# A change to a kernel

A Trainium2 kernel in raw Bass. Each change is traced through the code before it is run; then its result is given, and at the end why.

## The inputs

From the reference program:

~~~python
kernel_name = 'mk_conv_attn_hybrid_d2_conv_nchw256_r4_ddac19'
~~~

The reference program's inputs, by name, type and shape:

~~~text
x: float32 [4, 64, 56, 56]
L0_conv_w1c: float32 [32, 64]
L0_conv_b1c: float32 [32]
L0_conv_w2c: float32 [32, 64]
L0_conv_b2c: float32 [32]
L0_conv_w3c: float32 [64, 64]
L0_conv_b3c: float32 [64]
L0_conv_bn1_g: float32 [32]
L0_conv_bn1_b: float32 [32]
L0_conv_bn1_m: float32 [32]
L0_conv_bn1_v: float32 [32]
L0_conv_cw1: float32 [32, 32]
L0_conv_bn2_g: float32 [32]
L0_conv_bn2_b: float32 [32]
L0_conv_bn2_m: float32 [32]
L0_conv_bn2_v: float32 [32]
L0_conv_cw2: float32 [8, 32]
L0_conv_cw2_b: float32 [8]
L1_attn_att_w: float32 [192]
L1_attn_z_w: float32 [64, 128]
L1_attn_z_b: float32 [64]
L1_attn_r_w: float32 [64, 128]
L1_attn_r_b: float32 [64]
L1_attn_f_w: float32 [64, 128]
L1_attn_f_b: float32 [64]
L1_ffn_Wg: float32 [64, 8]
L1_ffn_bg: float32 [8]
L1_ffn_W1: float32 [8, 64, 256]
L1_ffn_b1: float32 [8, 256]
L1_ffn_W2: float32 [8, 256, 64]
L1_ffn_b2: float32 [8, 64]
~~~

## The kernel

This version passes the check below. Parts that the changes do not touch are left out, as marked.

~~~python
from contextlib import ExitStack
import numpy as np
import concourse.bass as bass
from concourse import mybir
F32 = mybir.dt.float32
F16 = mybir.dt.float16
ALU = mybir.AluOpType
ACT = mybir.ActivationFunctionType
AX = mybir.AxisListType
B, C, H, W = 4, 64, 56, 56
PIX = H * W
PAIRS = B // 2
K, PAD = 7, 3
# ... lines 14 to 16 left out
NQ = 4
ROWS = 8
CH = ROWS * W
NCH = H // ROWS
STEPS = 2 * K
# ... lines 22 to 25 left out
BANK = 512
EPS = 1e-5
def taps(j):
    return j // 2, NQ * (j % 2), NQ if j % 2 == 0 else K - NQ
# ... lines 30 to 42 left out
def conv_prepare(nc, x, consts, tok_c, cst, tok, x1, x2p, x3st):
    with ExitStack() as ctx:
        def sb(name, shape, dt=F32):
            return ctx.enter_context(nc.sbuf_tensor(name, shape, dt))
# ... lines 47 to 57 left out
        half = sb("cp_half", [128, 2])
# ... lines 59 to 83 left out
        with nc.Block() as block:
# ... lines 85 to 93 left out
            def _(pool):
                pool.wait_ge(var_ready, 1)
                pool.tensor_tensor(bnv[:, :], bnv[:, :], half[:, :], ALU.pow).then_inc(rstd_ready, 1)
                pool.wait_ge(var_ready, 2)
                pool.tensor_tensor(rstd[:, :], var[:, :], half[:, :], ALU.pow).then_inc(rstd_ready, 1)
            @block.vector
            def _(v):
# ... lines 101 to 106 left out
                v.tensor_copy(half[:, 0:1], vec("mhalf"))
                v.tensor_copy(half[:, 1:2], vec("mhalf"))
# ... lines 109 to 139 left out
                    v.tensor_scalar(xn[:, t, :], xin[:, t, :], gm[:, t, 0:1], rstd[:, t:t + 1],
                                    ALU.subtract, ALU.mult).then_inc(xn_ready, 1)
                x2v = x2p[:, :].rearrange("p (r c) -> p r c", c=WP)
                x3v = x3st[:, :, 0:PADDED].rearrange("p s (r c) -> p s r c", c=WP)
                LATE = PAD + (NCH - 1) * ROWS
                def sides(first, last):
                    for d in range(PAD):
                        for a, b in ((d, 2 * PAD - d), (WP - 1 - d, WP - 1 - 2 * PAD + d)):
                            v.tensor_copy(x2v[:, first:last, a], x2v[:, first:last, b])
                            ins = v.tensor_copy(x3v[:, :, first:last, a], x3v[:, :, first:last, b])
                    return ins
                v.memset(x3st[:, :, PADDED:STAGE], 0.0)
                v.wait_ge(evac_done, 4 * (NCH - 1))
                link(sides(PAD, LATE))
                for d in range(PAD):
                    v.tensor_copy(x2v[:, d, :], x2v[:, 2 * PAD - d, :])
                    v.tensor_copy(x3v[:, :, d, :], x3v[:, :, 2 * PAD - d, :])
                v.wait_ge(evac_done, 4 * NCH)
                link(sides(LATE, PAD + H))
                for d in range(PAD):
                    v.tensor_copy(x2v[:, HP - 1 - d, :], x2v[:, HP - 1 - 2 * PAD + d, :])
                    v.tensor_copy(x3v[:, :, HP - 1 - d, :], x3v[:, :, HP - 1 - 2 * PAD + d, :])
            @block.scalar
            def _(act):
                act.dma_start(cst[:, :], consts).then_inc(c_in, 16)
                act.wait_ge(c_in, 16)
                act.activation(first[:, :], vec("b1"), ACT.Identity, bias=vec("b2"))
                act.wait_ge(bn_ready, 1)
                x2v = x2p[:, :].rearrange("p (r c) -> p r c", c=WP)
                for k in range(NCH):
                    act.wait_ge(conv_done, k + 1)
                    ps = psx[:, k % 2, :, 0:CH]
                    rows = slice(PAD + k * ROWS, PAD + (k + 1) * ROWS)
                    act.activation(x1[:, k * CH:(k + 1) * CH], ps[:, 0, :], ACT.Identity,
                                   bias=tmp[:, 2:3], scale=tmp[:, 0:1]).then_inc(evac_done, 1)
                    act.activation(x2v[:, rows, PAD:PAD + W], ps[:, 1, :].rearrange("p (r c) -> p r c", c=W),
                                   ACT.Identity, bias=tmp[:, 3:4], scale=tmp[:, 0:1]).then_inc(evac_done, 1)
                    for s in range(2):
                        x3v = x3st[:, s, 0:PADDED].rearrange("p (r c) -> p r c", c=WP)
                        act.activation(x3v[:, rows, PAD:PAD + W],
                                       ps[:, 2 + s, :].rearrange("p (r c) -> p r c", c=W), ACT.Identity,
                                       bias=vec("b3b" if s else "b3a")).then_inc(evac_done, 1)
            @block.tensor
            def _(pe):
                def keep_running(times):
                    for _ in range(times):
                        pe.matmul(psx[:, 1, 3, 0:CH], mat("ident"), cst[:, 0:CH], start=True, stop=True)
                pe.wait_ge(c_in, 16)
                pe.wait_ge(bn_ready, 1)
                pe.transpose(psx[:, 1, 0, 0:128], cwt[:, :], mat("ident")).then_inc(cw_turned, 1)
                keep_running(6)
                pe.wait_ge(moments, 1)
                pe.matmul(psx[:, 0, 0, 0:4], mat("pair_mean"), mom[:, :, :].rearrange("p t m -> p (t m)"),
                          start=True, stop=True).then_inc(grouped, 1)
                keep_running(3)
                for k in range(NCH):
                    if k == 1:
                        pe.wait_ge(cw_copied, 1)
                    if k >= 2:
                        pe.wait_ge(evac_done, 4 * (k - 1))
                    for o, name, i in ((0, "w1", 0), (1, "w2", 0), (2, "w3", 0), (3, "w3", PAIRS)):
                        for t in range(PAIRS):
                            if k == 0 and o == 0:
                                pe.wait_ge(xn_ready, t + 1)
                            part = slice(64 * t, 64 * t + 64)
                            ins = pe.matmul(psx[part, k % 2, o, 0:CH], mat(name, i + t)[:, part],
                                            xn[:, t, k * CH:(k + 1) * CH], start=True, stop=True,
                                            tile_position=(0, 64 * t))
                    ins.then_inc(conv_done, 1)
def conv_main(nc, x, cst, front, win, x3st, x3_dram, x3_sent, conv_out, tres_in, early_added, cout, rden_q):
    with ExitStack() as ctx:
        def sb(name, shape, dt=F32):
            return ctx.enter_context(nc.sbuf_tensor(name, shape, dt))
        def psum(name, shape):
            return ctx.enter_context(nc.psum_tensor(name, shape, F32))
        def sem(name):
            return ctx.enter_context(nc.semaphore(name))
        QCH = CH // NQ
        EXT = QCH // 2
        ND, RING = 3, 18
# ... lines 220 to 226 stand in the diff
        rden = sb("cm_rden", [128, CH])
        ps_hid = psum("cm_ps_hid", [128, B, BANK])
        ps_lg = psum("cm_ps_lg", [128, BANK])
        ps_acc = psum("cm_ps_acc", [128, 2, BANK])
        ps_ev = psum("cm_ps_ev", [128, BANK])
        sub_done = sem("cm_sub_done")
        relu_done = sem("cm_relu_done")
        hid_done = sem("cm_hid_done")
        hrelu_done = sem("cm_hrelu_done")
        logit_done = sem("cm_logit_done")
        logit_out = sem("cm_logit_out")
        run_done = sem("cm_run_done")
        rot_done = sem("cm_rot_done")
        top_done = sem("cm_top_done")
        shift_done = sem("cm_shift_done")
        ev_done = sem("cm_ev_done")
        ext_done = sem("cm_ext_done")
        win_in = [sem(f"cm_win_in{a}") for a in range(2)]
        prod_done = sem("cm_prod_done")
        acc_done = sem("cm_acc_done")
        acc_out = sem("cm_acc_out")
        rden_done = sem("cm_rden_done")
        rden_placed = sem("cm_rden_placed")
        wide_done = sem("cm_wide_done")
        wide_out = sem("cm_wide_out")
        out_done = sem("cm_out_done")
        out_sent = sem("cm_out_sent")
        lanes_done = sem("cm_lanes_done")
        flat_ev_done = sem("cm_flat_ev_done")
        pool_prod_done = sem("cm_pool_prod_done")
        N = NCH * STEPS
        SHIFT_D, SUM_D = 17, 18
        LAST = STEPS - 1
        FIRST_TURN, SECOND_TURN = LAST + 2, LAST + 3
        OUT_D, WIDE_D, MUL_D = LAST + SUM_D + 1, LAST + SUM_D + 2, LAST + SUM_D + 3
        TURNS = range(-1, N - STEPS + MUL_D + 1)
        def mat(name, n=128):
            a = CONV_COLS[name][0]
            return cst[:, a:a + n]
        def vec(name):
            a = CONV_COLS["vec"][0] + VEC[name]
            return cst[:, a:a + 1]
# ... lines 269 to 297 stand in the diff
            return win[:, c % 2, 4 * hs:4 * hs + 4, dy * WP:(dy + ROWS) * WP] \
                .rearrange("p s (r c) -> p s r c", c=WP)[:, :, :, x0:x0 + W]
        def lane_bias(s):
            return vec("cw2b" if taps(s % STEPS)[2] == NQ else "cw2b3")
        tres, xa = tokens_of_front(front), second_window(win)
        with nc.Block() as block:
            @block.sync
            def _(sp):
                def fetch(t, cut, arrived):
                    sp.dma_start(tres[:, t, cut], conv_out[2 * t:2 * t + 2].rearrange("b c n -> (b c) n")[:, cut]) \
                        .then_inc(arrived, 16)
                for b in range(B):
                    dst = bass.AP(tensor=x3_dram.tensor, offset=b * NH * SP * STAGE,
                                  ap=[[STAGE, 4], [SP * STAGE, NH], [4 * STAGE, 2], [1, STAGE]])
                    sp.dma_start(dst, x3st[32 * b:32 * b + 32, :, :]).then_inc(x3_sent, 16)
                sp.wait_ge(x3_sent, 64)
                for i in range(NCH + 2):
                    if i < NCH:
                        if i >= 2:
                            sp.wait_ge(prod_done, (i - 1) * 2 * STEPS)
                        for b in range(B):
                            src = bass.AP(tensor=x3_dram.tensor, offset=b * NH * SP * STAGE + i * (ROWS * WP),
                                          ap=[[1, NQ], [SP * STAGE, NH], [STAGE, SP], [1, WIN]])
                            sp.dma_start(win[32 * b:32 * b + 32, i % 2, :, :], src).then_inc(win_in[i % 2], 16)
                    if 2 <= i < NCH + 1:
                        c = i - 2
                        sp.wait_ge(out_done, c + 1)
                        for r in range(4):
                            dst = bass.AP(tensor=conv_out.tensor, offset=r * PIX + c * CH,
                                          ap=[[C * PIX, B], [SP * PIX, NH], [4 * PIX, 2], [1, CH]])
                            sp.dma_start(dst, cout[32 * r:32 * r + 32, :, :]).then_inc(out_sent, 16)
                        sp.wait_ge(out_sent, (c + 1) * 64)
# ... lines 330 to 336 stand in the diff
                                .then_inc(tres_in[t], 16)
            @block.gpsimd
            def _(pool):
                def sub(s):
                    c, k = divmod(s, STEPS)
                    dy, x0, n = taps(k)
                    if s >= ND:
                        pool.wait_ge(hid_done, s - ND + 1)
                    a = bass.AP(tensor=front, offset=c * CH, ap=[[PIX + PADDED, 128], [0, n], [1, CH]])
                    b = bass.AP(tensor=front, offset=c * (ROWS * WP) + PIX + dy * WP + x0,
                                ap=[[PIX + PADDED, 128], [1, n], [WP, ROWS], [1, W]])
                    pool.tensor_tensor(diff[:, s % ND, 0:n, :].rearrange("p n (r c) -> p n r c", c=W),
                                       a.rearrange("p n (r c) -> p n r c", c=W), b, ALU.subtract).then_inc(sub_done, 1)
                def shift(s):
                    c, k = divmod(s, STEPS)
                    if k == 0:
                        pool.wait_ge(top_done, 2 * c + 2)
                    pool.tensor_tensor(lg[:, s % RING, :], lg[:, s % RING, :], topb[:, :],
                                       ALU.subtract).then_inc(shift_done, 1)
                def product(s, hs):
                    c = s // STEPS
                    pool.wait_ge(win_in[c % 2], 64 * (c // 2 + 1))
                    pool.wait_ge(flat_ev_done, pool_halves(s, hs))
                    halves_free(pool, s, hs)
                    ev = lg[:, s % RING, :].unsqueeze(1).broadcast_to([128, 4, CH])
                    pool.tensor_tensor(halves_of(s)[:, hs, :, 0:CH].rearrange("p s (r c) -> p s r c", c=W),
                                       ev.rearrange("p s (r c) -> p s r c", c=W), window_of(s, hs),
                                       ALU.mult).then_inc(pool_prod_done, 1)
# ... lines 365 to 374 stand in the diff
                pool.tensor_tensor(tres[:, 0, early], tres[:, 0, early], xa[:, 0, early],
                                   ALU.add).then_inc(early_added, 1)
            @block.vector
            def _(v):
                def running(s):
                    c, k = divmod(s, STEPS)
                    v.wait_ge(logit_out, s + 1)
                    if k == 0:
                        if c >= 2:
                            v.wait_ge(rot_done, 2 * (c - 1))
                        v.tensor_scalar(top[:, c % 2, :], ps_lg[:, 0:CH], lane_bias(s), None,
                                        ALU.add).then_inc(run_done, 1)
                    else:
                        v.wait_ge(run_done, s)
                        v.scalar_tensor_tensor(out=top[:, c % 2, :], in0=ps_lg[:, 0:CH], scalar=lane_bias(s),
                                               in1=top[:, c % 2, :], op0=ALU.add, op1=ALU.max).then_inc(run_done, 1)
                def across(c, turn):
                    v.wait_ge(rot_done, 2 * c + turn + 1)
                    if turn == 1 and c >= 1:
                        v.wait_ge(shift_done, c * STEPS)
                    v.tensor_tensor(topb[:, :] if turn else top[:, c % 2, :], ps_lg[:, 0:CH], top[:, c % 2, :],
                                    ALU.max).then_inc(top_done, 1)
                def product(s, hs):
                    c, k = divmod(s, STEPS)
                    if by_pool(s, hs):
                        return
                    if k == 0 and hs == 0:
                        v.wait_ge(win_in[c % 2], 64 * (c // 2 + 1))
                    v.wait_ge(ev_done, s + 1)
                    halves_free(v, s, hs)
                    ev = wide_ev(s).unsqueeze(1).broadcast_to([128, 4, CH])
                    v.tensor_tensor(halves_of(s)[:, hs, :, 0:CH].rearrange("p s (r c) -> p s r c", c=W),
                                    ev.rearrange("p s (r c) -> p s r c", c=W), window_of(s, hs),
                                    ALU.mult).then_inc(prod_done, 1)
                v.memset(hid[96:128, 1, :, :], 0.0).then_inc(lanes_done, 1)
                v.memset(rden_d[:, :, :], 0.0).then_inc(lanes_done, 1)
                for T in TURNS:
                    c = chunk_at(T, MUL_D)
                    if c is not None:
                        v.wait_ge(wide_out, c + 1)
                        v.tensor_tensor(cout[:, :, :], cout[:, :, :],
                                        rden[:, :].unsqueeze(1).broadcast_to([128, 2, CH]),
                                        ALU.mult).then_inc(out_done, 1)
                    c = chunk_at(T, WIDE_D)
                    if c is not None:
                        v.wait_ge(acc_out, c + 1)
                        v.reciprocal(rden_q[:, :, :], rden_q[:, :, :]).then_inc(rden_done, 1)
                    if step_at(T, 2) is not None:
                        running(T - 2)
                    if step_at(T, SUM_D) is not None:
# ... lines 425 to 434 stand in the diff
                    n = taps(s % STEPS)[2]
                    act.wait_ge(sub_done, s + 1)
                    act.activation(diff[:, s % ND, 0:n, :], diff[:, s % ND, 0:n, :], ACT.Relu).then_inc(relu_done, 1)
                def hidden(s):
                    n = 32 * taps(s % STEPS)[2]
                    act.wait_ge(hid_done, s + 1)
                    if s >= 2:
                        act.wait_ge(logit_done, s - 1)
                    act.activation(hid[0:n, s % 2, :, :], ps_hid[0:n, :, 0:CH], ACT.Relu,
                                   bias=vec("t2")[0:n]).then_inc(hrelu_done, 1)
                def logits(s):
                    act.wait_ge(logit_done, s + 1)
                    act.activation(lg[:, s % RING, :], ps_lg[:, 0:CH], ACT.Identity,
# ... lines 448 to 456 stand in the diff
                    halves_free(act, s, 1)
                    act.activation(halves_of(s)[:, :, :, CH:CH + EXT],
                                   lg[:, s % RING, :].rearrange("p (r h n) -> p h r n", h=2, n=EXT),
                                   ACT.Exp).then_inc(ext_done, 1)
                    if by_pool(s, 0) or by_pool(s, 1):
                        act.wait_ge(ext_done, s + 1)
                        act.activation(lg[:, s % RING, :], lg[:, s % RING, :], ACT.Exp).then_inc(flat_ev_done, 1)
                def sums_out(c):
                    act.wait_ge(acc_done, (c + 1) * 2 * STEPS)
                    if c >= 1:
                        act.wait_ge(out_sent, c * 64)
                    act.copy(rden_q[:, :, :], ps_acc[:, :, CH:CH + EXT])
                    act.copy(cout[:, :, :], ps_acc[:, :, 0:CH]).then_inc(acc_out, 1)
                def place(c):
                    act.wait_ge(rden_done, c + 1)
                    if c == 0:
                        act.wait_ge(lanes_done, 2)
                    else:
                        act.wait_ge(wide_done, c)
                    for q in range(NQ):
                        part = slice(32 * q, 32 * q + 32)
                        ins = act.copy(rden_d[part, q, :], rden_q[part, :, :].rearrange("p h n -> p (h n)"))
                    ins.then_inc(rden_placed, 1)
                def widened(c):
                    act.wait_ge(wide_done, c + 1)
                    if c >= 1:
                        act.wait_ge(out_done, c)
                    act.copy(rden[:, :], ps_lg[:, 0:CH]).then_inc(wide_out, 1)
                for T in TURNS:
                    if step_at(T, SUM_D) is not None:
                        exp_wide(T - SUM_D)
                    if step_at(T, -1) is not None:
                        front_relu(T + 1)
                    c = chunk_at(T, WIDE_D)
                    if c is not None:
                        place(c)
                    if step_at(T, SUM_D) is not None:
                        exp_ext(T - SUM_D)
                    if step_at(T, 0) is not None:
                        hidden(T)
                    if c is not None:
                        widened(c)
                    c = chunk_at(T, OUT_D)
                    if c is not None:
                        sums_out(c)
                    if step_at(T, 1) is not None:
                        logits(T - 1)
            @block.tensor
            def _(pe):
                def hidden(s):
                    n = taps(s % STEPS)[2]
                    if s >= 1:
                        pe.wait_ge(hrelu_done, s)
                    pe.wait_ge(relu_done, s + 1)
                    for q in range(n):
                        for b in range(B):
                            rows = slice(32 * b, 32 * b + 32)
                            ins = pe.matmul(ps_hid[32 * q:32 * q + 32, b, 0:CH], mat("cw1")[rows, 32 * b:32 * b + 32],
                                            diff[rows, s % ND, q, :], start=True, stop=True,
                                            tile_position=(32 * b, 32 * q))
                    ins.then_inc(hid_done, 1)
                def logits(s):
                    c, k = divmod(s, STEPS)
                    pe.wait_ge(hrelu_done, s + 1)
                    if s >= 1:
                        pe.wait_ge(run_done, s)
                    if k < 2 and c >= 1:
                        pe.wait_ge(top_done, 2 * (c - 1) + k + 1)
                    if s == 1:
                        pe.wait_ge(lanes_done, 1)
                    for b in range(B):
                        ins = pe.matmul(ps_lg[32 * b:32 * b + 32, 0:CH], mat("cw2", 32), hid[:, s % 2, b, :],
                                        start=True, stop=True, tile_position=(0, 32 * b))
                    ins.then_inc(logit_done, 1)
                def rotate(c, turn):
                    pe.wait_ge(run_done, min(N, (c + 1) * STEPS + turn))
                    if turn == 1:
                        pe.wait_ge(top_done, 2 * c + 1)
                    pe.matmul(ps_lg[:, 0:CH], mat("rot1" if turn else "rot2"), top[:, c % 2, :], start=True,
                              stop=True).then_inc(rot_done, 1)
                def widen(c, T):
                    pe.wait_ge(run_done, min(N, T - 1))
                    pe.wait_ge(rden_placed, c + 1)
                    pe.matmul(ps_lg[:, 0:CH], mat("tap_sum_all"), rden_d[:, :, :].rearrange("p q n -> p (q n)"),
                              start=True, stop=True).then_inc(wide_done, 1)
                    pe.wait_ge(wide_out, c + 1)
                def sums(s, hs):
                    c, k = divmod(s, STEPS)
                    if hs == 0:
                        if k == 0 and c >= 1:
                            pe.wait_ge(acc_out, c)
                        pe.wait_ge(ext_done, s + 1)
                    if by_pool(s, hs):
                        pe.wait_ge(pool_prod_done, pool_halves(s, hs))
                    else:
                        pe.wait_ge(prod_done, vector_halves(s, hs))
                    for r in range(4):
                        ins = pe.matmul(ps_acc[32 * r:32 * r + 32, hs, 0:CH + EXT], mat("tap_in", 32),
                                        halves_of(s)[:, hs, r, :], start=(k == 0), stop=(k == STEPS - 1),
                                        tile_position=(0, 32 * r))
                    ins.then_inc(acc_done, 1)
                for T in TURNS:
                    if step_at(T, 0) is not None:
                        hidden(T)
                    if step_at(T, SUM_D + 1) is not None:
# ... lines 562 to 568 stand in the diff
                        widen(c, T)
                    if step_at(T, 1) is not None:
# ... lines 571 to 576 stand in the diff
GROUP = 4
NG = -(-NT // GROUP)
E, HID = 8, 256
HT = E * HID // 128
EP = E // 2
BACK = 13
TOK_COLS, TOK_N = columns([
    ("ident", 128), ("centre", 128), ("drop", 128), ("wx", 3 * 128), ("wa", 3 * C), ("den", 128), ("fold", C), ("tap_sum_all", 128), ("tvec", 12)])
FFN_COLS, FFN_N = columns([
    ("w1", E * HID), ("w2", HT * C), ("b1", HT), ("b2", EP), ("wg", 2 * E), ("bg", 2 * E), ("rank", 2 * E),
    ("spread", 2 * EP * 128)])
TVEC = {n: i for i, n in enumerate(["keep", "one", "wa", "wb", "wc", "bz", "br", "bf"])}
def tokens_of_front(front):
    return front[:, 0:PAIRS * PIX].rearrange("p (t n) -> p t n", t=PAIRS)
def second_window(win):
    return win[:, 1, :, :].rearrange("p s n -> p (s n)")[:, 0:PAIRS * PIX].rearrange("p (t n) -> p t n", t=PAIRS)
def columns_of(k):
    return slice(k * CH, (k + 1) * CH) if isinstance(k, int) else bass.ds(k * CH, CH)
def tile_tokens(n):
    return TT if n < NT - 1 else LAST
def group_tiles(g):
    return range(GROUP * g, min(NT, GROUP * (g + 1)))
def attention(nc, tok, tres, xa, xhat, xT, xs, vh, vl, wa, attn, early_added, tres_in, t1_dram, in_t, rden_dram,
              conv_out, cout, rden_q):
    with ExitStack() as ctx:
        def sb(name, shape, dt=F32):
            return ctx.enter_context(nc.sbuf_tensor(name, shape, dt))
        def psum(name, shape):
            return ctx.enter_context(nc.psum_tensor(name, shape, F32))
        def sem(name):
            return ctx.enter_context(nc.semaphore(name))
        QT = 4
        HALF_KEYS = (NT - 1) // 2 * TT
        KEYS = HALF_KEYS // 4
        LOW = HALF_KEYS + LAST
        END = slice(HALF_KEYS, LOW)
        STRETCH = 96
        PARTS = 8
        MAXIMA = NT * PARTS
        SPREAD, SPREAD_LOW = 16 * 6, 16 * 3
        BLOCK_AT, INVERT_AT = 1, 13
        RB, TURN_BANK, PROJECT_BANK = 3, 1, 2
        BACK_AFTER = 3
        DP, DN = 16, CH // 16
        NP = 3
        prob = sb("at_prob", [128, NP, 2, CH])
        prob_last = sb("at_prob_last", [128, CH])
        mpart = sb("at_mpart", [TT, NT, PARTS])
        mtop = sb("at_mtop", [TT, QT])
        mrow = sb("at_mrow", [QT, TT], F16)
        proj = sb("at_proj", [128, 2 * C])
        proj_first = sb("at_proj_first", [128, 2 * C])
        ones_row = sb("at_ones_row", [2, STRETCH], F16)
        vbias = sb("at_vbias", [128, 1])
        rden = sb("at_rden", [128, CH])
        halves = sb("at_halves", [DP, 2, DN])
        den = sb("at_den", [DP, DN])
        var = sb("at_var", [128, PAIRS, 2 * NT])
        rstd = sb("at_rstd", [128, PAIRS, 2 * NT])
        mhalf = sb("at_mhalf", [128, 2 * NT])
        flat = attn[:, :, :].rearrange("p b n -> p (b n)")
        sq = flat[:, 0:NT * 128].rearrange("p (n c) -> p n c", c=128)
        hi = [attn[:, B - PAIRS + t, :].bitcast(F16)[:, 0:PIX] for t in range(PAIRS)]
        lo = [attn[:, B - PAIRS + t, :].bitcast(F16)[:, PIX:2 * PIX] for t in range(PAIRS)]
        stage = flat[:, 0:2 * CH].rearrange("p (a n) -> p a n", a=2)
        moved_half = flat[:, 2 * CH:4 * CH].rearrange("p (a n) -> p a n", a=2)
        ps_s = psum("at_ps_s", [128, 2, 2, BANK])
        ps_m = psum("at_ps_m", [128, RB, BANK])
        ps_a = psum("at_ps_a", [128, BANK])
        SL = (NT + 1) // 2
        LAG = 2
        folded = sem("at_folded")
        proj_set = sem("at_proj_set")
        ones_set = sem("at_ones_set")
        added = sem("at_added")
        lanes_zero = sem("at_lanes_zero")
        lanes_inverted = sem("at_lanes_inverted")
        lanes_placed = sem("at_lanes_placed")
        widened = sem("at_widened")
        last_out = sem("at_last_out")
# ... lines 657 to 706 left out
        def steps(eng, body):
            assert NCH % 2 == 1
            for b in range(B):
                body(b, 0, b * NCH, b % 2)
                body(b, 1, b * NCH + 1, (b + 1) % 2)
                with eng.Fori(0, (NCH - 3) // 2) as pair:
# ... lines 713 to 754 left out
        def group_columns(g):
            tiles = group_tiles(g)
            return slice(tiles[0] * TT, tiles[0] * TT + sum(tile_tokens(n) for n in tiles))
        def first_bank(k):
            return ps_s[:, k % 4 // 2, k % 2, 0:CH]
        with nc.Block() as block:
            @block.sync
            def _(sp):
# ... lines 763 to 777 left out
                def stack(t):
# ... lines 779 to 789 left out
                    for i in range(2):
                        b = 2 * t + i
                        for half in range(2):
                            keys = slice(half * HALF_KEYS, (half + 1) * HALF_KEYS)
                            sp.dma_start(xs[64 * half:64 * half + C - 1, b, 0:HALF_KEYS],
# ... lines 795 to 798 left out
                        for half in range(2):
                            keys = slice(half * HALF_KEYS, (half + 1) * HALF_KEYS)
                            sp.dma_start(xs[64 * half:64 * half + 64, b, LOW:PIX],
# ... lines 802 to 869 left out
            def _(pe):
# ... lines 871 to 873 left out
                def turn(t, g):
# ... lines 875 to 885 left out
                def turn_back(t, g):
# ... lines 887 to 889 left out
                    elif g >= 2:
# ... lines 891 to 904 left out
                def rough_scores(b, q, i, j):
                    e = rough_range(b, q)[j]
                    a, part = divmod(e, PARTS)
                    kb, half = divmod(part, 2)
                    if j >= RB:
                        pe.wait_ge(rough_max, b * MAXIMA + e - RB + 1)
                    elif j == TURN_BANK and i > 0:
                        pe.wait_ge(top_half, i)
                    elif j == PROJECT_BANK and i > 0 and before(b, q, 1)[0] < B - 1:
                        pe.wait_ge(vl_done, i + NCH)
                    w = query_rows(a)
                    rows = slice(64 * half, 64 * half + 64)
                    queries = vh[rows, b, a * TT:a * TT + w]
                    n = rough_columns(e)
                    pe.matmul(ps_m[0:w, j % RB, 0:n], queries, xs[rows, b, kb * KEYS:kb * KEYS + n], start=True, stop=True,
                              tile_position=(64 * half, 0)).then_inc(rough_done, 1)
                def scores(m, k, n, par, s, part):
# ... lines 922 to 924 left out
                    if s == SL - 1:
                        half = vl if part else vh
                        ins = pe.matmul(bank[0:LAST, 0, :], xs[:, m, END], half[:, m, columns_of(k)],
                                        start=(part == 0), stop=(part == 1))
                    else:
                        for h, half in enumerate((vh, vl)):
                            for a in range(2):
                                rows = slice(64 * a, 64 * a + 64)
                                at = part * LOW + s * TT
                                ins = pe.matmul(bank[:, a, :], xs[rows, m, at:at + TT], half[rows, m, columns_of(k)],
# ... lines 935 to 937 left out
                def sums(m, n, s, a):
                    if a == 0:
                        if s == 0 and isinstance(n, int) and n == 0:
                            pe.wait_ge(prob_zero, 1)
                        elif s == 0:
# ... lines 943 to 957 left out
                for g in range(NG + 2):
                    if g < NG - 2:
                        turn(0, g)
# ... lines 961 to 967 left out
                    if NG - 2 <= g < NG:
                        turn(0, g)
# ... lines 970 to 978 left out
                def body(b, q, i, par):
# ... lines 980 to 990 left out
                    for s in range(SL):
# ... lines 992 to 997 left out
                        elif attend and s == 1 and i > 1:
# ... lines 999 to 1010 left out
                        if not attend:
                            if s == 0:
                                pe.wait_ge(vl_done, NCH)
                            if s < NG:
                                turn(1, s)
# ... lines 1016 to 1030 left out
            def _(act):
# ... lines 1032 to 1039 left out
                def body(b, q, i, par):
# ... lines 1041 to 1043 left out
                    for s in range(SL):
                        if s == BLOCK_AT and step not in ((0, 0), (0, 1)):
                            block_out(i - 2, par)
                        if step != (0, 0):
# ... lines 1048 to 1051 left out
                            elif NP <= s < SL - 1:
                                act.wait_ge(sum_done, n * SL + s - NP + 1)
                            elif s < NP and step != (0, 1):
# ... lines 1055 to 1091 left out
                width = CH // NQ
                for lane in range(NQ):
# ... lines 1094 to 1228 left out
def gates_and_experts(nc, tok, ffn_c, wa, xhat, xT, attn, tres, in_t, t1_dram, rden_dram, total, out):
    with ExitStack() as ctx:
        def sb(name, shape, dt=F32):
            return ctx.enter_context(nc.sbuf_tensor(name, shape, dt))
# ... lines 1233 to 1358 left out
        def tokens_of(g):
            tiles = group_tiles(g)
            return tiles[0] * TT, sum(tile_tokens(n) for n in tiles)
        def order(ep):
            return [((2 * ep + a) * 2 + h, a, h) for h in range(2) for a in range(2)]
        def units(eng, body):
            for u in range(2 * NCH):
                body(*divmod(u, NCH), u, divmod(u - 1, NCH) if u else None)
            for b in range(2, B):
                body(b, 0, b * NCH, (b - 1, NCH - 1))
                with eng.Fori(0, NCH // 2) as pair:
# ... lines 1370 to 1372 left out
        with nc.Block() as block:
# ... lines 1374 to 1405 left out
            def _(pe):
                def gate_input(n):
# ... lines 1408 to 1410 left out
                    elif n == 3 * PLAIN:
                        pe.wait_ge(w_out, NG)
                    elif n >= 4 and n < 3 * PLAIN:
# ... lines 1414 to 1432 left out
                def turn(t, g):
# ... lines 1434 to 1439 left out
                    elif g >= 2:
# ... lines 1441 to 1446 left out
                def turn_back(t, g):
# ... lines 1448 to 1450 left out
                    elif g >= 1:
                        pe.wait_ge(back_out, t * NG + g)
                    elif t > 0:
# ... lines 1454 to 1476 left out
                for i in range(FRONT):
# ... lines 1478 to 1483 left out
                    if 0 <= i - TURN_D < NG:
                        turn(0, i - TURN_D)
# ... lines 1486 to 1491 left out
                def aside(u, p):
# ... lines 1493 to 1498 left out
                    if u in (SECOND_AT, SECOND_AT + 1) and p % 2 == 0 and 4 * (u - SECOND_AT) + p // 2 < NG:
                        turn(1, 4 * (u - SECOND_AT) + p // 2)
# ... lines 1501 to 1507 left out
                def outer(j, b, k, u, before):
# ... lines 1509 to 1513 left out
                    elif j % HP2 == 0 and mixed(b, k) and ep == 1:
                        pe.wait_ge(part_done, u * EP)
                        pe.wait_ge(w_out, 2 * NG)
                    elif j % HP2 == 0:
# ... lines 1518 to 1533 left out
                def body(b, k, u, before):
# ... lines 1535 to 1547 left out
                    for ep in range(EP):
# ... lines 1549 to 1555 left out
                        elif before:
                            weights(*before, u - 1, EP - 1)
                        for j in group:
                            if ep > 0:
                                outer(j - HP2, b, k, u, before)
                            elif before:
# ... lines 1562 to 1580 left out
            def _(act):
                def tanh(t, k, j):
# ... lines 1583 to 1586 left out
                    elif j == 0 and t == 1 and k == EARLY:
# ... lines 1588 to 1874 left out
def token_constants(w):
# ... lines 1876 to 1911 left out
    for i in range(2):
        for e in range(E):
            for half in (0, 32):
                m[half + i * E + e, i, e // 2, e % 2, :] = 1.0
# ... lines 1916 to 1927 left out
def build(nc, x, conv_c, tok_c, ffn_c, out):
# ... lines 1929 to 1932 left out
    with ExitStack() as whole:
        def sb(name, shape):
            return whole.enter_context(nc.sbuf_tensor(name, shape, F32))
# ... lines 1936 to 1942 left out
        rden_q = sb("rden_q", [128, 2, CH // NQ // 2])
# ... lines 1944 to 1955 left out
        with nc.sbuf_tensor("attn", [128, B, PIX], F32) as attn:
            with nc.sbuf_tensor("vh", [128, B, PIX], F16) as vh, nc.sbuf_tensor("vl", [128, B, PIX], F16) as vl:
# ... lines 1958 to 1961 left out
def conv_constants(w):
# ... lines 1963 to 1991 left out
    lanes = [(b, q, h) for b in range(B) for q in range(NQ) for h in range(NH)]
    put("tap_in", np.array([[float(p == (b, p[1], h)) for b in range(B) for h in range(NH)] for p in lanes], f))
    for turn in (1, 2):
        put(f"rot{turn}", np.array([[float(p == (b, (q + turn) % NQ, h)) for b, q, h in lanes] for p in lanes], f))
# ... lines 1996 to 2003 left out
    rows["cw2b3"] = np.where(np.array([q for b, q, h in lanes]) < NQ - 1, rows["cw2b"], f(-1.0e30))
# ... lines 2005 to 2022 left out
~~~

## The check

Each version is built for the chip and then run in the instruction-level simulator with its race detector on. The run must end, and the outputs must be finite and agree with the reference within bounds. A version can fail by a data race, a semaphore race, a deadlock, NaN or inf, wrong values, a read of memory that it has not written, or a refusal by the build. The simulator fills memory that was never written with NaN and refuses most reads of bytes that still belong to an earlier tile. The race detector takes semaphore waits and drains, with what follows from them, as order. Queue order serves between TensorE's matmuls and transposes, except in the row-tile case below; on another engine it does not order a compute instruction's write after an earlier compute instruction's read, whatever the distance. It also counts as data races, when nothing orders them, two engines on one PSUM bank and 32-partition quadrant, reads included; two matmuls from different row tiles of one tiling mode into one bank and quadrant; and two Pool instructions in which different Q7 cores both read or both write the same 16 partitions, the cores being counted from each operand's start partition. A wait on an engine's compute instruction covers its earlier compute instructions. Most reads of SBUF or PSUM bytes last written under another tensor's name are refused, padding included.

## Change 1, to the kernel above

~~~diff
--- before.py
+++ after.py
@@ -220,7 +220,7 @@
         diff = sb("cm_diff", [128, ND, NQ, CH])
         hid = sb("cm_hid", [128, 2, B, CH])
         lg = sb("cm_lg", [128, RING, CH])
-        prod = sb("cm_prod", [128, 2, NQ, CH + EXT])
+        prod = sb("cm_prod", [128, 2, 2, NQ, CH + EXT])
         top = sb("cm_top", [128, 2, CH])
         topb = sb("cm_topb", [128, CH])
         rden_d = sb("cm_rden_d", [128, NQ, QCH])
@@ -269,29 +269,38 @@
         def step_at(T, d):
             return T - d if 0 <= T - d < N else None
         def chunk_at(T, d):
+            if d == SECOND_TURN and T == N + 1:
+                return NCH - 1
             c, k = divmod(T - d, STEPS)
+            if d == SECOND_TURN and c == NCH - 1:
+                return None
             return c if k == 0 and 0 <= c < (NCH - 1 if d in (WIDE_D, MUL_D) else NCH) else None
-        D0 = N - STEPS
+        D0, W0 = N - STEPS, N - SUM_D
         SHIFTS_AHEAD = 6
         spare = diff[:, :, :, :].rearrange("p d q n -> p (d q n)")[:, 0:2 * NQ * (CH + EXT)] \
             .rearrange("p (h q n) -> p h q n", h=2, q=NQ)
+        EARLY_HALVES = [(W0, 1), (W0 + 1, 1)]
         def by_pool(s, hs):
-            return s >= D0 and (2 * (s - D0) + hs) % 3 == 1
+            half = 2 * (s - D0) + hs
+            return (s, hs) in EARLY_HALVES or half >= 4 and half % 3 == 1
         def pool_halves(s, hs):
-            return sum(by_pool(t, h) for t in range(D0, N) for h in range(2) if (t, h) <= (s, hs))
+            return sum(by_pool(t, h) for t in range(W0, N) for h in range(2) if (t, h) <= (s, hs))
         def vector_halves(s, hs):
             return 2 * s + hs + 1 - pool_halves(s, hs)
         def halves_of(s):
-            return spare if s >= D0 and (s - D0) % 2 == 0 else prod
+            if s < D0:
+                return prod[:, s % 2]
+            turn = (s - D0) % 3
+            return prod[:, (D0 + turn - 1) % 2] if turn else spare
         def wide_ev(s):
-            return ps_hid[:, s % B, 0:CH] if s >= D0 else ps_ev[:, 0:CH]
+            return ps_hid[:, s % B, 0:CH] if s >= W0 else ps_ev[:, 0:CH]
         def halves_free(eng, s, hs):
             if s == D0:
                 eng.wait_ge(hid_done, N)
             elif s > D0:
+                eng.wait_ge(acc_done, 2 * (s - 3) + hs + 1)
+            elif s >= 2:
                 eng.wait_ge(acc_done, 2 * (s - 2) + hs + 1)
-            elif s >= 1:
-                eng.wait_ge(acc_done, 2 * (s - 1) + hs + 1)
         def window_of(s, hs):
             c, k = divmod(s, STEPS)
             dy, x0, _ = taps(k)
@@ -330,7 +339,8 @@
                     if i == NCH:
                         sp.wait_ge(sub_done, N)
                         sp.wait_ge(hid_done, N)
-                        sp.wait_ge(prod_done, (NCH - 1) * 2 * STEPS)
+                        sp.wait_ge(prod_done, vector_halves(D0 - 1, 1))
+                        sp.wait_ge(pool_prod_done, len(EARLY_HALVES))
                         for t in range(PAIRS):
                             fetch(t, slice(0, PIX - CH), tres_in[t])
                             sp.dma_start(xa[:, t, :], x[2 * t:2 * t + 2].rearrange("b c h w -> (b c) (h w)")) \
@@ -365,10 +375,13 @@
                 for T in range(-1, N + SHIFT_D + SHIFTS_AHEAD):
                     if step_at(T, -1) is not None:
                         sub(T + 1)
+                    if T - SHIFT_D == D0:
+                        for half in EARLY_HALVES:
+                            product(*half)
                     if step_at(T, SHIFT_D) is not None:
                         shift(T - SHIFT_D)
                     for hs in range(2):
-                        if by_pool(T - SHIFT_D - SHIFTS_AHEAD, hs):
+                        if T - SHIFT_D - SHIFTS_AHEAD >= D0 and by_pool(T - SHIFT_D - SHIFTS_AHEAD, hs):
                             product(T - SHIFT_D - SHIFTS_AHEAD, hs)
                 early = slice(0, PIX - CH)
                 pool.wait_ge(tres_in[0], 32)
@@ -425,10 +438,12 @@
                         product(T - SUM_D, 0)
                     for turn, d in ((1, SECOND_TURN), (0, FIRST_TURN)):
                         c = chunk_at(T, d)
-                        if c is not None:
+                        if c is not None and (turn == 0 or c < NCH - 1):
                             across(c, turn)
                     if step_at(T, SUM_D) is not None:
                         product(T - SUM_D, 1)
+                    if chunk_at(T, SECOND_TURN) == NCH - 1:
+                        across(NCH - 1, 1)
             @block.scalar
             def _(act):
                 def front_relu(s):
@@ -448,9 +463,9 @@
                                    bias=lane_bias(s)).then_inc(logit_out, 1)
                 def exp_wide(s):
                     act.wait_ge(shift_done, s + 1)
-                    if s >= D0 + B:
+                    if s >= W0 + B:
                         act.wait_ge(prod_done, vector_halves(s - B, 1))
-                    elif 1 <= s < D0:
+                    elif 1 <= s < W0:
                         act.wait_ge(prod_done, 2 * s)
                     act.activation(wide_ev(s), lg[:, s % RING, :], ACT.Exp).then_inc(ev_done, 1)
                 def exp_ext(s):
@@ -562,7 +577,7 @@
                         sums(T - SUM_D - 1, 1)
                     for turn, d in ((1, SECOND_TURN), (0, FIRST_TURN)):
                         c = chunk_at(T, d)
-                        if c is not None:
+                        if c is not None and (turn == 0 or c < NCH - 1):
                             rotate(c, turn)
                     c = chunk_at(T, WIDE_D)
                     if c is not None:
@@ -571,6 +586,8 @@
                         logits(T - 1)
                     if step_at(T, SUM_D) is not None:
                         sums(T - SUM_D, 0)
+                    if chunk_at(T, SECOND_TURN) == NCH - 1:
+                        rotate(NCH - 1, 1)
 TT = 128
 NT = -(-PIX // TT)
 LAST = PIX - (NT - 1) * TT
~~~

### Trace

1. The hunks in order.
   - `prod` gains a parity dimension: 2·NQ·(CH+EXT) becomes twice that.
   - `chunk_at` moves the last chunk's second turn to T = N+1. `W0`, `EARLY_HALVES`, `by_pool`, `pool_halves`, `halves_of`, `wide_ev` and `halves_free` change which engine, SBUF slot and PSUM bank serve a step.
   - SP: the waits before the tres and xa fetches use `vector_halves` and `pool_prod_done`.
   - Pool: two early products are placed before `shift(D0)`.
   - Vector and PE: the last chunk's second turn is issued at the end of its iteration.
   - Scalar: `exp_wide` waits on thresholds built from `W0`.

2. Constants: NCH = 7, STEPS = 14, CH = 448, EXT = 56, N = 98, D0 = 84, SUM_D = 18, W0 = 80, FIRST_TURN = 15, SECOND_TURN = 16, OUT_D = 32, WIDE_D = 33.

3. Space. `prod` grows from 2·4·504·4 = 16128 bytes to 32256 bytes per partition. The sizes of the caller's buffers, and which of them share memory, are in left-out lines, so no total can be formed.

4. Slots of `halves_of`.
   - For s < 84 the slot is `prod[:, s % 2]`, and `halves_free` waits acc_done 2(s-2)+hs+1. For s = 2, hs = 0 that is 1, which is sums(0,0), the last reader of half 0 of slot 0.
   - s = 84 takes `spare` after hid_done 98. PE's hidden(97) has then read `diff`.
   - s = 85 takes prod[0] (84 % 2) and waits acc_done 2·82+hs+1, the reader of s = 82 in slot 0.
   - s = 86 takes prod[1] (85 % 2) and waits for s = 83, which sat in slot 1.
   - s = 87 takes spare and waits for s = 84. s = 97: 13 % 3 = 1 gives prod[0], and its predecessor s = 94 (10 % 3 = 1) had the same slot.
   The rotation is consistent.

5. Pool counts. Early halves are (80,1) and (81,1). From D0, `half >= 4 and half % 3 == 1` first gives half 4, which is (86,0), then 7, which is (87,1). `pool_halves(80,1)` = 1, `pool_halves(81,1)` = 2, `pool_halves(86,0)` = 3. Pool's order is (80,1), (81,1), then (86,0), so the increments match. `vector_halves(83,1)` = 168 - 2 = 166, and SP adds pool_prod_done 2, which covers the windows of chunk 5 in win[1].

6. Does the early pool product close a cycle?
   - PE at T = 99 runs sums(80,1), waiting pool_prod_done 1, before rotate(6,0).
   - Pool issues product(80,1) at T = 101, ahead of shift(84), the only shift needing top_done 14. It needs flat_ev_done 1, which Scalar issues in exp_ext(80) at T = 98, and acc_done 158, which is sums(78,1) on PE at T = 97.
   - product(81,1) needs exp_ext(81) at T = 99 and acc_done 160, which is sums(79,1) at T = 98.
   Nothing on this chain waits for rotate(6,·), so no deadlock.

7. The moved second turn. `chunk_at(99, SECOND_TURN)` returns 6, and `chunk_at(99, FIRST_TURN)` is (99-15)/14 = 6. On PE, rotate(6,0) waits run_done 98. Later rotate(6,1) waits top_done 13, so Vector has read ps_lg. Vector's across(6,1) waits rot_done 14 and shift_done 84, which is shift(83), issued at pool T = 100 before the early products. At T = 100 the new `return None` prevents a repeat. The turn happens once.

8. `wide_ev`: steps 80 to 83 now write `ps_hid[:, s % B, 0:CH]`. The earlier users of those banks are PE's hidden(97) and Scalar's `act.activation(hid[0:n, s % 2, :, :], ps_hid[0:n, :, 0:CH], ACT.Relu, ...)` for s = 97, which reads all four banks on partitions 0 to 95. Scalar issues that read at T = 97. `exp_wide(80)` comes at T = 98, first in the iteration, and writes ps_hid bank 0. PE's writes are ordered, because Scalar waited hid_done 98 before its read.

9. Is Scalar's read at T = 97 ordered before Scalar's write at T = 98? By the check, queue order on this engine does not order a write after an earlier read. The read's own signal is hrelu_done 98, so a Scalar wait that follows from it or from a later Scalar compute instruction's increment, or a drain, must stand between the two.
   - After hidden(97), iteration 97 still runs logits(96), waiting logit_done 97. PE's logits(96) waited hrelu_done 97 and run_done 96, not 98. Widened and sums_out do not run there: 97-33 = 64 and 97-32 = 65 are not multiples of 14.
   - In T = 98, exp_wide(80) waits only `shift_done, s + 1` = 81. With s = 80, `s >= W0 + B` (84) is false and `1 <= s < W0` is false, so the prod_done wait is gone.

10. Can shift_done 81 imply hrelu_done 98? Pool issues shift(80) at T = 97. Before it come sub(97), waiting hid_done 95, and older shifts; the last top_done wait was 12 for chunk 5. PE's hid_done 95 follows only from hrelu_done 94. Step 80 has k = 10, so shift(80) has no wait of its own. The chain does not reach hrelu_done 98.

11. Did the previous version have this gap? There the first write to ps_hid was exp_wide(84) at T = 102. Scalar's logits(97) at T = 98 had waited logit_done 98, and PE's logits(97) waits hrelu_done 98, so the read was covered. Now exp_wide(80) is issued before logits(97) in the same iteration. exp_wide(81) at T = 99 is covered; only step 80 lies outside. The accesses overlap on bank 0, partitions 0 to 95, columns 0 to 447.

12. Other ps_hid reuse: exp_wide(84) takes bank 0 again and waits prod_done `vector_halves(80,1)` = 161, covering Vector's product(80,0); (80,1) went to Pool and reads `lg`. The in-place flat exp waits ext_done s+1 after exp_ext's read, so that order is explicit, unlike the ps_hid one. `lg` slot 80 % 18 = 8 has no later logits write, since step 98 does not exist.

13. Weighing: slot rotation, counts, moved turn and pool order all close. The open pair is Scalar's hidden(97) read of ps_hid against Scalar's exp_wide(80) write to bank 0, with no wait chain on any schedule. Values would probably still be right, as the Trainium skill ("TensorE: Matmul & The Clock Gate") describes ScalarE as strict FIFO, but the race detector takes only waits and drains here. A build refusal for space stays possible, with the sum not formable. The forecast is a data race.

Verdict before the run: it fails with a data race (chance of passing: 12 in 100).

### Result

The version failed with a data race.

~~~text
RaceCondition: Single-core race (core 0)
WRITE(cm_ps_hid) without proper synchronization with prior op READ(cm_ps_hid) which is Activation instruction #517, but this WRITE is only synchronized with Activation instructions through #514.
Prior Instruction I-2790 : ACT Activation wait:S[cm_logit_done]>=96 out=[dt.float32@cm_hid_set+1792:[[3584, 96], [1, 1792]]] in=[dt.float32@cm_ps_hid_set:[[2048, 96], [512, 4], [1, 448]], dt.float32@cst_set+1865:[[1872, 96], [1, 1]], 1, 0] func=ActivationFunctionType.Relu  update:S[cm_hrelu_done]++1
Current Instruction I-2794 : ACT Activation wait:S[cm_shift_done]>=81 out=[dt.float32@cm_ps_hid_set:[[2048, 128], [1, 448]]] in=[dt.float32@cm_lg_set+3584:[[8064, 128], [1, 448]], 0, 1, 0] func=ActivationFunctionType.Exp  update:S[cm_ev_done]++1
~~~

## Trying a fix

Steps 9 to 11 found this. I-2790 is `hidden(97)`: its wait is `logit_done` 96, its read #517. I-2794 is `exp_wide(80)`: it waits `shift_done` 81, known only through #514. Scalar must wait for `hrelu_done` 98 before the first reuse of `ps_hid`, covering all banks.

~~~diff
--- before.py
+++ after.py
@@ -464,5 +464,7 @@
                 def exp_wide(s):
                     act.wait_ge(shift_done, s + 1)
-                    if s >= W0 + B:
+                    if s == W0:
+                        act.wait_ge(hrelu_done, N)
+                    elif s >= W0 + B:
                         act.wait_ge(prod_done, vector_halves(s - B, 1))
                     elif 1 <= s < W0:
~~~

`hidden(97)` makes the increment that takes `hrelu_done` to 98, and Scalar issues it in the iteration before `exp_wide(80)`, so the new wait cannot close a cycle. It orders steps 81 to 83 too, and the later bank reuse already waits for Vector's products. Slots, Pool counts and the moved turn recount cleanly. The space total, resting on left-out lines, and a race hidden behind this one remain as risks, but a pass is likely. Chance of passing: 88 in 100.

The patched version passed the check.

The run confirms that the wait for `hrelu_done` 98 closes the reported race and that nothing behind it fails the check; the patched version was not run on a chip. It cures the fault: the wait rests on the read's own increment and is taken once, at step 80. It gives up no part of the change. The space doubt is gone, too.

## Why change 1 failed

The rule comes from the check: ScalarE queue order does not order a write after an earlier read, whatever the distance. Before the change, `logits(97)` stood between the two and its wait followed from the read.

On a chip harm is unlikely. The Trainium skill's ScalarE page gives about 93 ns of overlap between neighbours, while a whole ACTIVATE, `logits(96)`, lies between these two. This is not run on a chip.

The trace in hindsight. Steps 8 to 10 decided it, and step 11 found why the passing kernel was covered and that only step 80 lies outside. The run bears them out.

The space doubt of step 3, which rested on left-out buffer sizes, is settled: the version was built and simulated. The slot rotation, Pool counts, Pool order and moved turn of steps 4 to 7 stay unchanged in the patched version, whose pass supports them under this check. No second fault showed.

To carry over. When a change makes an engine overwrite bytes of SBUF or PSUM earlier than before, find that engine's own last read of those bytes and check that a drain stands between the two, or a wait that follows from the increment of the read or of a later compute instruction on that engine. A later wait that used to cover it may now be issued after the write.
